# A change to a kernel

A Trainium2 kernel in Tile for eight cores. Each change is traced through the code before it is run; then its result is given, and at the end why.

## The inputs

From the reference program:

~~~python
kernel_name = 'mk_xattn_seq_d1_seqx_r4_669047'
~~~

The reference program's inputs, by name, type and shape, before any split over the cores:

~~~text
x: bfloat16 [32, 256, 320]
ctx_2048: bfloat16 [32, 120, 512]
fside_S_0: bfloat16 [256]
L0_xattn_W_q: bfloat16 [320, 320]
L0_xattn_W_k: bfloat16 [512, 320]
L0_xattn_W_v: bfloat16 [512, 320]
L0_xattn_W_k_ip: bfloat16 [512, 320]
L0_xattn_W_v_ip: bfloat16 [512, 320]
L0_xattn_W_out: bfloat16 [320, 320]
L0_xattn_b_out: bfloat16 [320]
~~~

## The kernel

This version passes the check below.

~~~python
import numpy as np
import concourse.bass as bass
from concourse import mybir
from concourse.kernels.custom_comms.operand import get_peer_info
from concourse.libnrt import PhysicalAddress, logical_to_physical_core_id
AF = mybir.ActivationFunctionType
ALU = mybir.AluOpType
AX = mybir.AxisListType
BF = mybir.dt.bfloat16
F32 = mybir.dt.float32
NB, S, C, T, TX, E, H = 4, 256, 320, 120, 116, 512, 20
def input_shard_spec():
    c = ("core_a", "core_b", "hbm")
    return {"x": (c, None, None), "ctx_2048": (c, None, None)}
def _const_tables():
    p = np.arange(128)
    tab = np.zeros((128, 34), np.float32)
    for hl in range(8):
        tab[:, hl * 4 : 4 + hl * 4] = (p // 16 == hl)[:, None]
    tab[:, 32] = (p % 32) < 16
    tab[:, 33] = (p % 32) >= 16
    return tab
def kernel(tc, ins, outs):
    nc = tc.nc
    x, ctx, fs = ins["x"], ins["ctx_2048"], ins["fside_S_0"]
    wq, wk, wv = ins["L0_xattn_W_q"], ins["L0_xattn_W_k"], ins["L0_xattn_W_v"]
    wki, wvi = ins["L0_xattn_W_k_ip"], ins["L0_xattn_W_v_ip"]
    wo, bo = ins["L0_xattn_W_out"], ins["L0_xattn_b_out"]
    out = outs[0]
    tab_d = nc.inline_tensor(_const_tables(), name="tab")
    ET = mybir.EngineType
    LO, HI = float(2.0**-60), float(2.0**60)
    LS = float(2.0**8)
    with (
        tc.sbuf_pool(name="const", bufs=1) as cp,
        tc.sbuf_pool(name="pp", bufs=12) as ppool,
        tc.sbuf_pool(name="small", bufs=2) as sm,
        tc.psum_pool(name="psS", bufs=2) as psS,
        tc.psum_pool(name="psU", bufs=2) as psU,
        tc.psum_pool(name="psW", bufs=2) as psW,
    ):
        tab = cp.tile([128, 34], F32, name="tabs")
        hm = tab[:, 0:32]
        idn = cp.tile([128, 128], BF, name="idn")
        ones = cp.tile([128, 128], BF, name="ones")
        xs = cp.tile([128, 8, 384], BF, name="xs")
        ctxs = cp.tile([128, NB, E], BF, name="ctxs")
        Wq = cp.tile([128, 3, 384], BF, name="Wq")
        Wk = cp.tile([128, 4, 384], BF, name="Wk")
        Wv = cp.tile([128, 4, C], BF, name="Wv")
        Wki = cp.tile([128, 4, 384], BF, name="Wki")
        Wvi = cp.tile([128, 4, 384], BF, name="Wvi")
        Wo = cp.tile([128, 3, C], BF, name="Wo")
        Wpc = cp.tile([128, NB, C], BF, name="Wpc")
        bob = cp.tile([128, C], BF, name="bob")
        msk = cp.tile([128, 2], BF, name="msk")
        xT = cp.tile([128, NB, 3, S], BF, name="xT")
        qT = cp.tile([128, NB, 3, S], BF, name="qT")
        ctxT = cp.tile([128, NB, 4, T], BF, name="ctxT")
        kE = cp.tile([128, NB, 3, TX], BF, name="kE")
        kO = cp.tile([128, NB, 3, TX], BF, name="kO")
        G = cp.tile([128, NB, T], BF, name="G")
        V = cp.tile([128, NB, H, 21], BF, name="V")
        rnip = cp.tile([128, 16], F32, name="rnip")
        ipx = cp.tile([16, E], BF, name="ipx")
        ipT = cp.tile([128, 4, 16], BF, name="ipT")
        kipb = cp.tile([128, 3, NB, 32], BF, name="kipb")
        vipb = cp.tile([128, 3, NB, 80], BF, name="vipb")
        aip = cp.tile([128, NB, 2, 80], F32, name="aip")
        comb = [cp.tile([128, 2, 512], BF, name=f"comb{i}") for i in range(2)]
        res = cp.tile([128, 8, C], BF, name="res")
        gath = cp.tile([128, NB, 7, 2 * C], BF, name="gath")
        lnb = cp.tile([128, 1], F32, name="lnb")
        lnb2 = cp.tile([128, 1], F32, name="lnb2")
        rmx = cp.tile([128, 2, 2, H], F32, name="rmx")
        rmn = cp.tile([128, 2, 2, H], F32, name="rmn")
        good = cp.tile([128, 4 * H], BF, name="good")
        goodb = cp.tile([128, 4 * H], BF, name="goodb")
        flag = cp.tile([1, 1], F32, name="flag")
        flags = cp.tile([1, 8], F32, name="flags")
        fsum = cp.tile([1, 1], F32, name="fsum")
        fint = cp.tile([1, 1], mybir.dt.int32, name="fint")
        res2 = cp.tile([128, 8, C], BF, name="res2")
        gath2 = cp.tile([128, 7, 8 * C], BF, name="gath2")
        def kview(w):
            return w[:, :].rearrange("(k p) c -> p k c", p=128)
        def load_x(b, eng):
            eng.dma_start(
                out=xs[:, 2 * b : 2 * b + 2, 0:C],
                in_=x[b].rearrange("(st p) c -> p st c", p=128),
            )
        nc.scalar.dma_start(out=ctxs[0:T, 0, :], in_=ctx[0])
        load_x(0, nc.sync)
        nc.scalar.dma_start(out=Wk[:, :, 0:C], in_=kview(wk))
        nc.sync.dma_start(out=Wq[:, 0:2, 0:C], in_=kview(wq[0:256, :]))
        nc.sync.dma_start(out=Wq[0:64, 2, 0:C], in_=wq[256:320, :])
        nc.sync.dma_start(out=tab[:], in_=tab_d[:, :])
        nc.scalar.preload_act_table_set("natural_log_exp_and_others")
        warm = cp.tile([128, 512], BF, name="warm")
        nc.vector.memset(warm[:], 0.0)
        nc.gpsimd.memset(idn[:], 0.0)
        nc.gpsimd.affine_select(
            out=idn[:],
            in_=idn[:],
            compare_op=ALU.not_equal,
            fill=1.0,
            base=0,
            pattern=[[-1, 128]],
            channel_multiplier=1,
        )
        nc.vector.memset(xs[:, 0:2, C:384], 0.0)
        nc.vector.memset(Wk[:, :, C:384], 0.0)
        nc.gpsimd.memset(Wq[:, :, C:384], 0.0)
        nc.gpsimd.memset(Wq[64:128, 2, :], 0.0)
        nc.gpsimd.memset(xs[:, 2:8, C:384], 0.0)
        for b in range(NB):
            nc.sync.dma_start(out=ipx[4 * b : 4 * b + 4, :], in_=ctx[b, TX:T, :])
        nc.sync.dma_start(out=Wki[:, :, 0:C], in_=kview(wki))
        nc.sync.dma_start(out=Wvi[:, :, 0:C], in_=kview(wvi))
        nc.sync.dma_start(out=Wv[:], in_=kview(wv))
        nc.sync.dma_start(out=ctxs[0:T, 1, :], in_=ctx[1])
        load_x(1, nc.sync)
        nc.sync.dma_start(out=Wo[:, 0:2, :], in_=kview(wo[0:256, :]))
        nc.sync.dma_start(out=Wo[0:64, 2, :], in_=wo[256:320, :])
        nc.sync.dma_start(out=msk[:], in_=fs[:].rearrange("(st p) -> p st", p=128))
        for b in range(NB):
            nc.sync.dma_start(out=Wpc[80:81, b, :], in_=bo[:].unsqueeze(0))
        for b in (2, 3):
            nc.sync.dma_start(out=ctxs[0:T, b, :], in_=ctx[b])
            load_x(b, nc.sync)
        nc.gpsimd.memset(ones[:], 1.0)
        nc.gpsimd.memset(lnb[:], float(np.log(0.5)))
        nc.gpsimd.memset(lnb2[:], float(0.5 * np.log(LS)))
        nc.gpsimd.memset(Wki[:, :, C:384], 0.0)
        nc.gpsimd.memset(Wvi[:, :, C:384], 0.0)
        nc.gpsimd.memset(rmx[:], 1.0)
        nc.gpsimd.memset(rmn[:], 1.0)
        nc.gpsimd.memset(vipb[:], 0.0)
        nc.gpsimd.memset(V[:, :, :, 16:17], 1.0)
        for cb in comb:
            nc.gpsimd.memset(cb[:, :, 320:384], 0.0)
            nc.gpsimd.memset(cb[:, :, 464:465], 1.0)
        def wtile(shape, dt, name):
            return psW.tile(shape, dt, name=name, tag="W")
        def prep_ctxT(b):
            ct = wtile([128, 4, 128], BF, "ct")
            for k in range(4):
                nc.tensor.transpose(
                    ct[:, k, 0:T], ctxs[0:T, b, k * 128 : (k + 1) * 128], idn[0:T, 0:T]
                )
            yield
            nc.scalar.copy(ctxT[:, b, :, :], ct[:, :, 0:T])
        def prep_xT(b):
            xt = wtile([128, 3, S], BF, "xt")
            for k in range(3):
                for st in range(2):
                    nc.tensor.transpose(
                        xt[:, k, st * 128 : (st + 1) * 128],
                        xs[:, 2 * b + st, k * 128 : (k + 1) * 128],
                        idn[:],
                    )
            yield
            nc.vector.tensor_copy(xT[:, b, :, :], xt[:])
        def prep_q(b, js, eng="act"):
            qp = wtile([128, 2, S], F32, "qp")
            for i, j in enumerate(js):
                for k in range(3):
                    nc.tensor.matmul(
                        qp[:, i, :],
                        lhsT=Wq[:, k, j * 128 : (j + 1) * 128],
                        rhs=xT[:, b, k, :],
                        start=k == 0,
                        stop=k == 2,
                    )
            yield
            dst = qT[:, b, js[0] : js[-1] + 1, :]
            if eng == "act":
                nc.scalar.mul(dst, qp[:, 0 : len(js), :], 0.25)
            else:
                nc.vector.tensor_scalar(dst, qp[:, 0 : len(js), :], 0.25, None, op0=ALU.mult)
        def prep_kG(b, js=(0, 1, 2), withG=True, split=False):
            kp = wtile([128, 4, 128], F32, "kp")
            n = len(js)
            for i, j in enumerate(js):
                for k in range(4):
                    nc.tensor.matmul(
                        kp[:, i, 0:T],
                        lhsT=Wk[:, k, j * 128 : (j + 1) * 128],
                        rhs=ctxT[:, b, k, :],
                        start=k == 0,
                        stop=k == 3,
                    )
            if withG:
                for k in range(4):
                    nc.tensor.matmul(
                        kp[0:T, 3, 0:T],
                        lhsT=ctxT[:, b, k, :],
                        rhs=ctxT[:, b, k, :],
                        start=k == 0,
                        stop=k == 3,
                    )
            yield
            sj = slice(js[0], js[-1] + 1)
            nc.scalar.mul(kE[:, b, sj, :], kp[:, 0:n, 0:TX], tab[:, 32:33])
            if split:
                nc.vector.tensor_scalar(
                    kO[:, b, sj, :], kp[:, 0:n, 0:TX], tab[:, 33:34], None, op0=ALU.mult
                )
            else:
                nc.scalar.mul(kO[:, b, sj, :], kp[:, 0:n, 0:TX], tab[:, 33:34])
            if withG:
                nc.scalar.copy(G[0:TX, b, :], kp[0:TX, 3, 0:T])
        def prep_vc(b):
            nc.gpsimd.tensor_tensor(
                V[0:TX, b, :, 17:21],
                G[0:TX, b, TX:T].unsqueeze(1).to_broadcast([TX, H, 4]),
                rnip[0:TX, 4 * b : 4 * b + 4].unsqueeze(1).to_broadcast([TX, H, 4]),
                op=ALU.mult,
            )
            yield
        def prep_v(b):
            vp = wtile([128, 512], F32, "vp")
            for k in range(4):
                nc.tensor.matmul(
                    vp[0:TX, 0:C],
                    lhsT=ctxT[:, b, k, 0:TX],
                    rhs=Wv[:, k, :],
                    start=k == 0,
                    stop=k == 3,
                )
            yield
            nc.scalar.copy(
                V[0:TX, b, :, 0:16], vp[0:TX, 0:C].rearrange("p (h d) -> p h d", d=16)
            )
        def prep_rnip():
            junk = sm.tile([16, E], BF, name="junk", bufs=1)
            n2 = sm.tile([16, 1], F32, name="n2", bufs=1)
            nc.scalar.activation(junk[:], ipx[:], AF.Square, accum_out=n2[:])
            nc.vector.tensor_scalar(n2[:], n2[:], 1e-24, float(2.0**24), op0=ALU.max, op1=ALU.mult)
            nc.scalar.activation(n2[:], n2[:], AF.Ln)
            rn = sm.tile([16, 1], F32, name="rn", bufs=1)
            nc.scalar.activation(rn[:], n2[:], AF.Exp, bias=lnb[0:16], scale=-0.5)
            dg = sm.tile([16, 16], F32, name="dg", bufs=1)
            nc.vector.tensor_scalar(
                dg[:], idn[0:16, 0:16], rn[:, 0:1], float(2.0**12), op0=ALU.mult, op1=ALU.mult
            )
            on32 = sm.tile([16, 128], F32, name="on32", bufs=1)
            nc.gpsimd.memset(on32[:], 1.0)
            rp = wtile([128, 512], F32, "rp")
            nc.tensor.matmul(rp[:, 0:16], lhsT=on32[:], rhs=dg[:], start=True, stop=True)
            yield
            nc.vector.tensor_copy(rnip[:], rp[:, 0:16])
        def prep_ipT():
            it = wtile([128, 4, 16], BF, "it")
            for k in range(4):
                nc.tensor.transpose(
                    it[:, k, :], ipx[:, k * 128 : (k + 1) * 128], idn[0:16, 0:16]
                )
            yield
            nc.vector.tensor_copy(ipT[:], it[:])
        def prep_ip(which):
            W = (Wki, Wvi)[which]
            ip = wtile([128, 512], F32, "ip")
            for j in range(3):
                for k in range(4):
                    nc.tensor.matmul(
                        ip[:, j * 16 : (j + 1) * 16],
                        lhsT=W[:, k, j * 128 : (j + 1) * 128],
                        rhs=ipT[:, k, :],
                        start=k == 0,
                        stop=k == 3,
                    )
            yield
            for j in range(3):
                nh = 8 if j < 2 else 4
                dst = (
                    kipb[:, j, :, 0 : 4 * nh]
                    if which == 0
                    else vipb[:, j, :, 32 * j : 32 * j + 4 * nh]
                )
                nc.vector.tensor_tensor(
                    dst.rearrange("p b (h n) -> p b h n", n=4),
                    ip[:, j * 16 : (j + 1) * 16]
                    .rearrange("p (b n) -> p b n", n=4)
                    .unsqueeze(2)
                    .to_broadcast([128, NB, nh, 4]),
                    hm[:, 0 : 4 * nh]
                    .rearrange("p (h n) -> p h n", n=4)
                    .unsqueeze(1)
                    .to_broadcast([128, NB, nh, 4]),
                    op=ALU.mult,
                )
        def prep_wa(b):
            wp = wtile([128, 512], F32, "wp")
            for j in range(3):
                kk = 128 if j < 2 else 64
                nc.tensor.matmul(
                    wp[0:80, 0:C],
                    lhsT=vipb[0:kk, j, b, :],
                    rhs=Wo[0:kk, j, :],
                    start=j == 0,
                    stop=j == 2,
                )
            for st in range(2):
                for j in range(3):
                    n = 32 if j < 2 else 16
                    o = C + st * 80 + j * 32
                    nc.tensor.matmul(
                        wp[:, o : o + n],
                        lhsT=qT[:, b, j, st * 128 : (st + 1) * 128],
                        rhs=kipb[:, j, b, 0:n],
                        start=True,
                        stop=True,
                    )
            yield
            nc.scalar.copy(Wpc[0:80, b, :], wp[0:80, 0:C])
            nc.scalar.copy(
                aip[:, b, :, :], wp[:, C : C + 160].rearrange("p (s f) -> p s f", s=2)
            )
        def heat(n):
            hp = psU.tile([128, 512], F32, name="hp", tag="U")
            for _ in range(n):
                nc.tensor.matmul(
                    hp[:], lhsT=warm[:, 0:128], rhs=warm[:], start=True, stop=True
                )
        Pt, Wt, St, Sp = {}, {}, {}, {}
        def unit_S(b, u):
            sp = psS.tile([128, 2, 2, S], F32, name="sp", tag="S")
            for pr in range(2):
                for i in range(2):
                    slot = 2 * u + i
                    j, rg = slot // 4, 32 * (slot % 4)
                    nc.tensor.matmul(
                        sp[0:TX, i, pr, :],
                        lhsT=(kE, kO)[pr][rg : rg + 32, b, j, :],
                        rhs=qT[rg : rg + 32, b, j, :],
                        start=True,
                        stop=True,
                    )
            Sp[b, u] = sp
        def unit_exp(b, u):
            P = ppool.tile([128, 4, S], BF, name="P")
            nc.scalar.activation(
                P[0:TX].rearrange("p (i r) s -> p i r s", r=2), Sp[b, u][0:TX], AF.Exp
            )
            Pt[b, u] = P
        def unit_U(b, u):
            P = Pt[b, u]
            W = ppool.tile([128, 4, S], BF, name="W")
            for i in range(2):
                up = psU.tile([128, 2, S], F32, name="up", tag="U")
                nc.tensor.matmul(
                    up[0:TX],
                    lhsT=G[0:TX, b, 0:TX],
                    rhs=P[0:TX, 2 * i : 2 * i + 2, :],
                    start=True,
                    stop=True,
                )
                nc.vector.tensor_tensor(
                    W[0:TX, 2 * i : 2 * i + 2, :],
                    up[0:TX],
                    P[0:TX, 2 * i : 2 * i + 2, :],
                    op=ALU.mult,
                )
            Wt[b, u] = W
        def new_stats(b):
            for nm, sh in (("l2", [128, 2, H]), ("lu", [128, 2, 2, H]), ("rq", [128, 2, H]),
                           ("g", [128, 2, H, 4]), ("gm", [128, 2, H]), ("es", [128, 2, H])):
                St[b, nm] = sm.tile(sh, F32, name=nm)
        def pv_mm(b, pv, st, hs):
            sl = slice(st * 128, (st + 1) * 128)
            for h in hs:
                nc.tensor.matmul(
                    pv[:, h * 22 : h * 22 + 21],
                    lhsT=Pt[b, h // 4][0:TX, h % 4, sl],
                    rhs=V[0:TX, b, h, :],
                    start=True,
                    stop=True,
                )
                nc.tensor.matmul(
                    pv[:, h * 22 + 21 : h * 22 + 22],
                    lhsT=Wt[b, h // 4][0:TX, h % 4, sl],
                    rhs=ones[0:TX, 0:1],
                    start=True,
                    stop=True,
                )
        def pv_evac(b, pvv, ss):
            n = ss.stop - ss.start
            l2, lu, rq, g = (St[b, nm] for nm in ("l2", "lu", "rq", "g"))
            l, qf = pvv[:, :, :, 16], pvv[:, :, :, 21]
            rl, uu = lu[:, 0, ss, :], lu[:, 1, ss, :]
            nc.scalar.activation(l2[:, ss, :], l, AF.Square, scale=1e-12)
            nc.vector.reciprocal(rl, l)
            nc.vector.tensor_tensor(uu, qf, l2[:, ss, :], op=ALU.max)
            nc.scalar.activation(rq[:, ss, :], uu, AF.Ln, scale=LS)
            nc.scalar.activation(rq[:, ss, :], rq[:, ss, :], AF.Exp, bias=lnb2[:], scale=-0.5)
            nc.vector.tensor_tensor(
                comb[b % 2][:, ss, 0:C].rearrange("p s (h d) -> p s h d", d=16),
                pvv[:, :, :, 0:16],
                rl.unsqueeze(3).to_broadcast([128, n, H, 16]),
                op=ALU.mult,
            )
            nc.vector.tensor_tensor(
                g[:, ss],
                pvv[:, :, :, 17:21],
                rq[:, ss, :].unsqueeze(3).to_broadcast([128, n, H, 4]),
                op=ALU.mult,
            )
        def fin_pv(b, st):
            if st == 0:
                new_stats(b)
            pv = wtile([128, 512], F32, "pv")
            pv_mm(b, pv, st, range(H))
            yield
            pv_evac(
                b,
                pv[:, 0:440].rearrange("p (s h e) -> p s h e", s=1, e=22),
                slice(st, st + 1),
            )
        def check_acc(b):
            lu = St[b, "lu"]
            nc.vector.tensor_tensor(rmx[:], rmx[:], lu[:], op=ALU.max)
            nc.vector.tensor_tensor(rmn[:], rmn[:], lu[:], op=ALU.min)
        def check_task(b):
            yield
            check_acc(b)
        def fin_ch1(b, eng):
            g, gm = St[b, "g"], St[b, "gm"]
            gf = g[:].rearrange("p s h n -> p s (h n)")
            eng.tensor_tensor(gf, gf, aip[:, b, :, :], op=ALU.add)
            yield
            nc.vector.tensor_reduce(gm[:], g[:], axis=AX.X, op=ALU.max)
            eng.tensor_tensor(
                g[:], g[:], gm[:].unsqueeze(3).to_broadcast([128, 2, H, 4]), op=ALU.subtract
            )
        def fin_ch2(b, eng):
            g, es = St[b, "g"], St[b, "es"]
            yield
            nc.scalar.activation(g[:], g[:], AF.Exp)
            nc.vector.tensor_reduce(es[:], g[:], axis=AX.X, op=ALU.add)
            nc.vector.reciprocal(es[:], es[:])
            eng.tensor_tensor(
                es[:], es[:], msk[:].unsqueeze(2).to_broadcast([128, 2, H]), op=ALU.mult
            )
            eng.tensor_tensor(
                comb[b % 2][:, :, 384:464].rearrange("p s (h n) -> p s h n", n=4),
                g[:],
                es[:].unsqueeze(3).to_broadcast([128, 2, H, 4]),
                op=ALU.mult,
            )
        def fin_tpA(b):
            cb = comb[b % 2]
            tp = wtile([128, 2, 3, 128], BF, "tpA")
            for st in range(2):
                for k in range(3):
                    nc.tensor.transpose(
                        tp[:, st, k, :], cb[:, st, k * 128 : (k + 1) * 128], idn[:]
                    )
            yield
            ts = sm.tile([128, 2, 3, 128], BF, name="tsA")
            nc.vector.tensor_copy(ts[:], tp[:])
            St[b, "tsA"] = ts
        def fin_tpB(b):
            cb = comb[b % 2]
            tp = wtile([128, 2, 128], BF, "tpB")
            for st in range(2):
                nc.tensor.transpose(tp[0:81, st, :], cb[:, st, 384:465], idn[:])
            yield
            ts = sm.tile([128, 2, 128], BF, name="tsB")
            nc.vector.tensor_copy(ts[0:81], tp[0:81])
            St[b, "tsB"] = ts
        def fp_res(b, st, fp):
            for k in range(3):
                n = min(128, C - k * 128)
                nc.tensor.matmul(
                    fp[:, k * 128 : k * 128 + n],
                    lhsT=xT[:, b, k, st * 128 : (st + 1) * 128],
                    rhs=idn[:, 0:n],
                    start=k == 0,
                    stop=False,
                )
        def fp_text(b, st, fp):
            for k in range(3):
                kk = 128 if k < 2 else 64
                nc.tensor.matmul(
                    fp[:, 0:C],
                    lhsT=St[b, "tsA"][0:kk, st, k, :],
                    rhs=Wo[0:kk, k, :],
                    start=False,
                    stop=False,
                )
        def fp_ip(b, st, fp):
            nc.tensor.matmul(
                fp[:, 0:C],
                lhsT=St[b, "tsB"][0:81, st, :],
                rhs=Wpc[0:81, b, :],
                start=False,
                stop=True,
            )
        def fin_fp(b, st, dst=None):
            dst = res if dst is None else dst
            fp = wtile([128, 512], F32, "fp")
            fp_res(b, st, fp)
            fp_text(b, st, fp)
            fp_ip(b, st, fp)
            yield
            nc.scalar.copy(dst[:, 2 * b + st, :], fp[:, 0:C])
        groups = [list(range(8))]
        def phys_of(arm, r):
            lg = arm.logical - arm.logical % 8 + r
            ph = logical_to_physical_core_id(lg, arm.node_id_4, trn_type="TRN2")
            return PhysicalAddress.from_phys(ph, node_id=arm.node_id_4)
        def exchange(cc, sem, slots, mine, store):
            for arm in tc.SwitchCoreId([ET.Pool, ET.SP], n=128):
                rank = arm.logical % 8
                root = phys_of(arm, 0)
                if rank == 0:
                    total = 0
                    for r in range(1, 8):
                        src = phys_of(arm, r)
                        total += bin(get_peer_info(src, root).peer_dma_mask).count("1")
                    cc.wait_entry_barrier(synchronizes=[slots])
                    cc.wait_inc(sem, total, acquire=[slots])
                    store()
                else:
                    peer = get_peer_info(arm.pa, root)
                    cc.remote_dma(
                        slots[:, rank - 1, :],
                        mine,
                        remote_sem=sem,
                        pid=peer.peer_pid,
                        routing_id=peer.peer_routing_id,
                        dma_engine_mask=peer.peer_dma_mask,
                    )
        def send(cc, b):
            def store():
                ob = out.rearrange("(r b) (st p) c -> b p r st c", b=NB, p=128)[b]
                nc.sync.dma_start(out=ob[:, 0], in_=res[:, 2 * b : 2 * b + 2, :])
                for r in range(1, 8):
                    nc.sync.dma_start(
                        out=ob[:, r],
                        in_=gath[:, b, r - 1, :].rearrange("p (st c) -> p st c", c=C),
                    )
            exchange(
                cc,
                cc.sems[b],
                gath[:, b],
                res[:, 2 * b : 2 * b + 2, :].rearrange("p s c -> p (s c)"),
                store,
            )
            yield
        def check_send(cc):
            nc.gpsimd.tensor_scalar(
                good[:], rmx[:].rearrange("p a s h -> p (a s h)"), HI, None, op0=ALU.is_le
            )
            nc.gpsimd.tensor_scalar(
                goodb[:], rmn[:].rearrange("p a s h -> p (a s h)"), LO, None, op0=ALU.is_ge
            )
            nc.gpsimd.tensor_tensor(good[:], good[:], goodb[:], op=ALU.mult)
            cq = wtile([128, 512], F32, "cq")
            nc.tensor.matmul(
                cq[0:1, 0 : 4 * H], lhsT=ones[:, 0:1], rhs=good[:], start=True, stop=True
            )
            nc.vector.tensor_reduce(flag[:], cq[0:1, 0 : 4 * H], axis=AX.X, op=ALU.add)
            cc.remote_dma_broadcast_einops(
                flags[:], flag[:], remote_sem=cc.sems[NB], repeat="R p f -> S p (R f)"
            )
        def check_recv(cc):
            cc.wait_inc(cc.sems[NB], 16, acquire=[flags[:]])
            nc.vector.tensor_reduce(fsum[:], flags[:], axis=AX.X, op=ALU.add)
            nc.vector.tensor_copy(fint[:], fsum[:])
        def run(t):
            for _ in t:
                pass
        def exact_P(b, u):
            P = ppool.tile([128, 4, S], BF, name="P")
            for st in range(2):
                sl = slice(st * 128, (st + 1) * 128)
                sp = psS.tile([128, 2, 512], F32, name="spx", tag="S")
                for i in range(2):
                    slot = 2 * u + i
                    j, rg = slot // 4, 32 * (slot % 4)
                    for pr in range(2):
                        nc.tensor.matmul(
                            sp[:, i, pr * TX : (pr + 1) * TX],
                            lhsT=qT[rg : rg + 32, b, j, sl],
                            rhs=(kE, kO)[pr][rg : rg + 32, b, j, :],
                            start=True,
                            stop=True,
                        )
                spv = sp[:, :, 0 : 2 * TX].rearrange("p i (r t) -> p i r t", t=TX)
                nm = sm.tile([128, 2, 2], F32, name="nm")
                nc.vector.tensor_reduce(nm[:], spv, axis=AX.X, op=ALU.max)
                nc.vector.tensor_scalar(nm[:], nm[:], -1.0, None, op0=ALU.mult)
                Px = sm.tile([128, 4, TX], BF, name="Px")
                for i in range(2):
                    for r in range(2):
                        nc.scalar.activation(
                            Px[:, 2 * i + r, :], spv[:, i, r, :], AF.Exp, bias=nm[:, i, r : r + 1]
                        )
                pt = wtile([128, 4, 128], BF, "pt")
                for h in range(4):
                    nc.tensor.transpose(pt[0:TX, h, :], Px[:, h, :], idn[:])
                nc.vector.tensor_copy(P[0:TX, :, sl], pt[0:TX])
            Pt[b, u] = P
        def exact_path(cc):
            for b in range(NB):
                for u in range(5):
                    exact_P(b, u)
                    unit_U(b, u)
                for t in (
                    fin_pv(b, 0),
                    fin_pv(b, 1),
                    fin_ch1(b, nc.vector),
                    fin_ch2(b, nc.vector),
                    fin_tpA(b),
                    fin_tpB(b),
                    fin_fp(b, 0, res2),
                    fin_fp(b, 1, res2),
                ):
                    run(t)
            def store():
                ob = out.rearrange("(r b) (st p) c -> p r (b st) c", b=NB, p=128)
                nc.sync.dma_start(out=ob[:, 0], in_=res2[:])
                for r in range(1, 8):
                    nc.sync.dma_start(
                        out=ob[:, r],
                        in_=gath2[:, r - 1, :].rearrange("p (q c) -> p q c", c=C),
                    )
            exchange(
                cc,
                cc.sems[NB + 1],
                gath2[:],
                res2[:].rearrange("p q c -> p (q c)"),
                store,
            )
        pre, post = {}, {}
        def add(n, t):
            post.setdefault(n, []).append(t)
        add(1, prep_rnip())
        add(1, prep_ipT())
        add(1, prep_vc(0))
        add(2, prep_ip(0))
        add(2, prep_v(0))
        add(3, prep_ip(1))
        add(4, prep_wa(0))
        for b in range(1, NB):
            n0 = 5 * (b - 1)
            add(n0, prep_ctxT(b))
            add(n0 + 1, prep_xT(b))
            add(n0 + 2, prep_kG(b))
            add(n0 + 2, prep_q(b, (0, 1)))
            add(n0 + 3, prep_vc(b))
            add(n0 + 3, prep_q(b, (2,)))
            add(n0 + 3, prep_v(b))
            add(n0 + 4, prep_wa(b))
        LAST = NB - 1
        with tc.collective(
            replica_groups=groups, shared_outs=[gath[:], gath2[:], flags[:]], sems=NB + 2
        ) as cc:
            for b in range(LAST):
                n0 = 5 * (b + 1)
                fast = b == LAST - 1
                eng = nc.vector if fast else nc.gpsimd
                add(n0, fin_pv(b, 0))
                add(n0 + (0 if fast else 1), fin_pv(b, 1))
                add(n0 + (1 if fast else 2), fin_ch1(b, eng))
                add(n0 + (1 if fast else 2), fin_tpA(b))
                add(n0 + (2 if fast else 3), fin_ch2(b, eng))
                add(n0 + (3 if fast else 4), check_task(b))
                add(n0 + (3 if fast else 4), fin_tpB(b))
                add(n0 + (3 if fast else 5), fin_fp(b, 0))
                add(n0 + (4 if fast else 6), fin_fp(b, 1))
                add(n0 + (4 if fast else 6), send(cc, b))
            with tc.manual_schedule(engines={ET.PE, ET.Activation, ET.DVE}):
                U = [(n // 5, n % 5) for n in range(5 * NB)]
                heat(7)
                run(prep_ctxT(0))
                run(prep_xT(0))
                heat(1)
                run(prep_kG(0, (0,), True, True))
                run(prep_q(0, (0,), "dve"))
                heat(1)
                unit_S(*U[0])
                unit_S(*U[1])
                unit_exp(*U[0])
                run(prep_kG(0, (1, 2), False))
                run(prep_q(0, (1, 2), "dve"))
                pv3 = None
                for n in range(5 * NB):
                    if n + 2 < 5 * NB:
                        unit_S(*U[n + 2])
                    if n + 1 < 5 * NB:
                        unit_exp(*U[n + 1])
                    unit_U(*U[n])
                    for t in post.get(n, []):
                        run(t)
                    if n >= 5 * NB - 2:
                        if pv3 is None:
                            new_stats(LAST)
                            pv3 = psS.tile([128, 2, 512], F32, name="pv3", tag="S")
                            hs = range(0, 12)
                        else:
                            hs = range(12, 16)
                        for st in range(2):
                            pv_mm(LAST, pv3[:, st, :], st, hs)
                fp3 = psS.tile([128, 2, 512], F32, name="fp3", tag="S")
                for st in range(2):
                    pv_mm(LAST, pv3[:, st, :], st, range(16, 20))
                for st in range(2):
                    fp_res(LAST, st, fp3[:, st, :])
                pv_evac(
                    LAST,
                    pv3[:, :, 0:440].rearrange("p s (h e) -> p s h e", e=22),
                    slice(0, 2),
                )
                run(fin_ch1(LAST, nc.vector))
                run(fin_tpA(LAST))
                run(fin_ch2(LAST, nc.vector))
                run(fin_tpB(LAST))
                check_acc(LAST)
                for st in range(2):
                    fp_text(LAST, st, fp3[:, st, :])
                for st in range(2):
                    fp_ip(LAST, st, fp3[:, st, :])
                nc.scalar.copy(res[:, 2 * LAST, :], fp3[:, 0, 0:C])
                nc.vector.tensor_copy(res[:, 2 * LAST + 1, :], fp3[:, 1, 0:C])
                run(send(cc, LAST))
                check_send(cc)
            check_recv(cc)
            v = nc.values_load(fint[0:1, 0:1])
            with tc.If(v < 8 * 128 * 4 * H):
                exact_path(cc)
~~~

## The check

Each version is built for the chip and then run in the instruction-level simulator with its race detector on. The run must end, and the outputs must be finite and agree with the reference within bounds. A version can fail by a data race, a semaphore race, a deadlock, NaN or inf, wrong values, a read of memory that it has not written, or a refusal by the build. The simulator fills memory that was never written with NaN and refuses most reads of bytes that still belong to an earlier tile. Tile gives a tile its slot at its first write; tiles of one tag take their slots in the order in which the code first writes them, while other ready work may be reordered; a deadlock over slots is found when the kernel is built.

## Change 1, to the kernel above

~~~diff
--- before.py
+++ after.py
@@ -80,7 +80,8 @@
         flags = cp.tile([1, 8], F32, name="flags")
         fsum = cp.tile([1, 1], F32, name="fsum")
         fint = cp.tile([1, 1], mybir.dt.int32, name="fint")
-        res2 = cp.tile([128, 8, C], BF, name="res2")
+        xsf = xs[:].rearrange("p q c -> p (q c)")[:, 0 : 8 * C]
+        res2 = xsf.rearrange("p (q c) -> p q c", c=C)
         gath2 = cp.tile([128, 7, 8 * C], BF, name="gath2")
         def kview(w):
             return w[:, :].rearrange("(k p) c -> p k c", p=128)
@@ -139,6 +140,7 @@
         nc.gpsimd.memset(V[:, :, :, 16:17], 1.0)
         for cb in comb:
             nc.gpsimd.memset(cb[:, :, 320:384], 0.0)
+            nc.gpsimd.memset(cb[:, :, 465:512], 0.0)
             nc.gpsimd.memset(cb[:, :, 464:465], 1.0)
         def wtile(shape, dt, name):
             return psW.tile(shape, dt, name=name, tag="W")
@@ -246,6 +248,7 @@
             )
             on32 = sm.tile([16, 128], F32, name="on32", bufs=1)
             nc.gpsimd.memset(on32[:], 1.0)
+            yield
             rp = wtile([128, 512], F32, "rp")
             nc.tensor.matmul(rp[:, 0:16], lhsT=on32[:], rhs=dg[:], start=True, stop=True)
             yield
@@ -392,6 +395,7 @@
             nc.scalar.activation(l2[:, ss, :], l, AF.Square, scale=1e-12)
             nc.vector.reciprocal(rl, l)
             nc.vector.tensor_tensor(uu, qf, l2[:, ss, :], op=ALU.max)
+            yield
             nc.scalar.activation(rq[:, ss, :], uu, AF.Ln, scale=LS)
             nc.scalar.activation(rq[:, ss, :], rq[:, ss, :], AF.Exp, bias=lnb2[:], scale=-0.5)
             nc.vector.tensor_tensor(
@@ -412,7 +416,7 @@
             pv = wtile([128, 512], F32, "pv")
             pv_mm(b, pv, st, range(H))
             yield
-            pv_evac(
+            yield from pv_evac(
                 b,
                 pv[:, 0:440].rearrange("p (s h e) -> p s h e", s=1, e=22),
                 slice(st, st + 1),
@@ -435,7 +439,6 @@
             )
         def fin_ch2(b, eng):
             g, es = St[b, "g"], St[b, "es"]
-            yield
             nc.scalar.activation(g[:], g[:], AF.Exp)
             nc.vector.tensor_reduce(es[:], g[:], axis=AX.X, op=ALU.add)
             nc.vector.reciprocal(es[:], es[:])
@@ -448,6 +451,21 @@
                 es[:].unsqueeze(3).to_broadcast([128, 2, H, 4]),
                 op=ALU.mult,
             )
+            yield
+        def fin_tp(b):
+            cb = comb[b % 2]
+            tp = wtile([128, 2, 4, 128], BF, "tp")
+            for st in range(2):
+                for k in range(3):
+                    nc.tensor.transpose(
+                        tp[:, st, k, :], cb[:, st, k * 128 : (k + 1) * 128], idn[:]
+                    )
+                nc.tensor.transpose(tp[:, st, 3, :], cb[:, st, 384:512], idn[:])
+            yield
+            ts = sm.tile([128, 2, 4, 128], BF, name="ts")
+            nc.vector.tensor_copy(ts[:], tp[:])
+            St[b, "tsA"] = ts[:, :, 0:3, :]
+            St[b, "tsB"] = ts[:, :, 3, :]
         def fin_tpA(b):
             cb = comb[b % 2]
             tp = wtile([128, 2, 3, 128], BF, "tpA")
@@ -621,7 +639,7 @@
                     run(t)
             def store():
                 ob = out.rearrange("(r b) (st p) c -> p r (b st) c", b=NB, p=128)
-                nc.sync.dma_start(out=ob[:, 0], in_=res2[:])
+                nc.sync.dma_start(out=ob[:, 0], in_=res2)
                 for r in range(1, 8):
                     nc.sync.dma_start(
                         out=ob[:, r],
@@ -631,29 +649,33 @@
                 cc,
                 cc.sems[NB + 1],
                 gath2[:],
-                res2[:].rearrange("p q c -> p (q c)"),
+                xsf,
                 store,
             )
-        pre, post = {}, {}
-        def add(n, t):
-            post.setdefault(n, []).append(t)
-        add(1, prep_rnip())
-        add(1, prep_ipT())
-        add(1, prep_vc(0))
-        add(2, prep_ip(0))
-        add(2, prep_v(0))
-        add(3, prep_ip(1))
-        add(4, prep_wa(0))
-        for b in range(1, NB):
+        ev = {}
+        def add(t, *slots):
+            for n, ph in slots:
+                ev.setdefault((n, ph), []).append(t)
+        def phase(n, ph):
+            for t in ev.get((n, ph), []):
+                next(t, None)
+        def pe(t, n, *more):
+            add(t, (n, "C"), (n + 1, "B"), *more)
+        add(prep_rnip(), (1, "B"), (2, "C"), (3, "B"))
+        pe(prep_ipT(), 2)
+        pe(prep_ip(0), 3)
+        pe(prep_ip(1), 4)
+        for b in range(NB):
             n0 = 5 * (b - 1)
-            add(n0, prep_ctxT(b))
-            add(n0 + 1, prep_xT(b))
-            add(n0 + 2, prep_kG(b))
-            add(n0 + 2, prep_q(b, (0, 1)))
-            add(n0 + 3, prep_vc(b))
-            add(n0 + 3, prep_q(b, (2,)))
-            add(n0 + 3, prep_v(b))
-            add(n0 + 4, prep_wa(b))
+            if b > 0:
+                pe(prep_ctxT(b), max(n0 - 1, 0))
+                pe(prep_xT(b), max(n0, 1))
+                pe(prep_kG(b), n0 + 1)
+                pe(prep_q(b, (0, 1)), n0 + 1)
+                pe(prep_q(b, (2,)), n0 + 3)
+            add(prep_vc(b), (n0 + 6 if b else 3, "B"))
+            pe(prep_v(b), n0 + 3 if b else 1)
+            pe(prep_wa(b), n0 + 4 if b else 5)
         LAST = NB - 1
         with tc.collective(
             replica_groups=groups, shared_outs=[gath[:], gath2[:], flags[:]], sems=NB + 2
@@ -662,16 +684,22 @@
                 n0 = 5 * (b + 1)
                 fast = b == LAST - 1
                 eng = nc.vector if fast else nc.gpsimd
-                add(n0, fin_pv(b, 0))
-                add(n0 + (0 if fast else 1), fin_pv(b, 1))
-                add(n0 + (1 if fast else 2), fin_ch1(b, eng))
-                add(n0 + (1 if fast else 2), fin_tpA(b))
-                add(n0 + (2 if fast else 3), fin_ch2(b, eng))
-                add(n0 + (3 if fast else 4), check_task(b))
-                add(n0 + (3 if fast else 4), fin_tpB(b))
-                add(n0 + (3 if fast else 5), fin_fp(b, 0))
-                add(n0 + (4 if fast else 6), fin_fp(b, 1))
-                add(n0 + (4 if fast else 6), send(cc, b))
+                add(fin_pv(b, 0), (n0, "C"), (n0 + 1, "A"), (n0 + 1, "B"))
+                m = n0 if fast else n0 + 2
+                add(fin_pv(b, 1), (m, "C"), (m + 1, "A"), (m + 1, "B"))
+                m += 1
+                ch1 = fin_ch1(b, eng)
+                add(ch1, (m, "B"), (m if fast else m + 1, "B"))
+                m += 1 if fast else 2
+                add(fin_ch2(b, eng), (m, "B"))
+                add(check_task(b), (m, "B"), (m, "B"))
+                m += 1
+                pe(fin_tp(b), m)
+                m += 1
+                pe(fin_fp(b, 0), m)
+                m += 0 if fast else 1
+                pe(fin_fp(b, 1), m)
+                add(send(cc, b), (m + 1, "B"))
             with tc.manual_schedule(engines={ET.PE, ET.Activation, ET.DVE}):
                 U = [(n // 5, n % 5) for n in range(5 * NB)]
                 heat(7)
@@ -688,13 +716,14 @@
                 run(prep_q(0, (1, 2), "dve"))
                 pv3 = None
                 for n in range(5 * NB):
+                    phase(n, "A")
+                    if n + 1 < 5 * NB:
+                        unit_exp(*U[n + 1])
                     if n + 2 < 5 * NB:
                         unit_S(*U[n + 2])
-                    if n + 1 < 5 * NB:
-                        unit_exp(*U[n + 1])
                     unit_U(*U[n])
-                    for t in post.get(n, []):
-                        run(t)
+                    phase(n, "B")
+                    phase(n, "C")
                     if n >= 5 * NB - 2:
                         if pv3 is None:
                             new_stats(LAST)
@@ -704,15 +733,19 @@
                             hs = range(12, 16)
                         for st in range(2):
                             pv_mm(LAST, pv3[:, st, :], st, hs)
+                for ph in "ABC":
+                    phase(5 * NB, ph)
                 fp3 = psS.tile([128, 2, 512], F32, name="fp3", tag="S")
                 for st in range(2):
                     pv_mm(LAST, pv3[:, st, :], st, range(16, 20))
                 for st in range(2):
                     fp_res(LAST, st, fp3[:, st, :])
-                pv_evac(
-                    LAST,
-                    pv3[:, :, 0:440].rearrange("p s (h e) -> p s h e", e=22),
-                    slice(0, 2),
+                run(
+                    pv_evac(
+                        LAST,
+                        pv3[:, :, 0:440].rearrange("p s (h e) -> p s h e", e=22),
+                        slice(0, 2),
+                    )
                 )
                 run(fin_ch1(LAST, nc.vector))
                 run(fin_tpA(LAST))
~~~

### Trace

1. Hunks in order.
 - `res2` becomes a view of `xs` (columns 0 to 2559 of 3072).
 - `comb` gains a memset of columns 465:512.
 - `prep_rnip` gains a yield before its `rp` tile (tag W).
 - `pv_evac` becomes a generator with one yield, and `fin_pv` delegates to it.
 - `fin_ch2` moves its yield to the end.
 - `fin_tp` replaces tpA/tpB for b = 0 to 2 with one W tile.
 - The store and exchange of the exact path use `res2` and `xsf`.
 - `post` becomes `ev`, keyed by (n, phase). `pe(t, n)` puts the first step in (n, "C") and the second in (n+1, "B").
 - The fin tasks are re-timed.
 - The loop runs A, exp, S, U, B, C, then one extra trip of phases at 20.
 - The final `pv_evac` is wrapped in `run`.

2. `res2` over `xs`: 8·320 = 2560 elements lie inside 8·384 = 3072, and the view `res2` has shape [128, 8, 320]. `xs` is last read by the transposes of `prep_xT`, and `exact_path` reads xT, qT, kE and kO but never xs. `fin_fp(b, st, res2)` indexes `dst[:, 2 * b + st, :]`, which works on a view. Writing it after those reads is a tracked WAR on one tile, so this is closed. Space shrinks by 5120 bytes per partition.

3. `comb` and `fin_tp`: the transpose reads `cb[:, st, 384:512]`. Columns 384:464 come from `fin_ch2`, 464 from the memset of 1.0, and 465:512 from the new memset. tp holds 2·4·128·2 bytes = 2048, one bank. `St[b, "tsB"]` is `ts[:, :, 3, :]`, and `fp_ip` indexes it `[0:81, st, :]`, which is legal. Closed for the shapes.

4. The swap of S and exp: `unit_exp(*U[n + 1])` reads an sp tile issued one trip earlier (U[0] and U[1] before the loop), so it exists under its key. The sp slot wanted by `unit_S(n+2)` is released by exp(n), one trip back. This order needs nothing later.

5. The new table for the first trips, with b=1 (n0=0):
 - ctxT(1): C0, B1.
 - xT(1): `max(n0, 1)` = 1, so C1, B2.
 - kG(1): C1, B2.
 - q(1,(0,1)): `n0 + 1` = 1, so C1, B2.
 - v(0): C1, B2.
 - q(1,(2,)) and v(1): C3, B4.
 - ip(0): C3, B4. ip(1): C4, B5.
 - wa(1): C4, B5.
 - ctxT(2): C4, B5.

6. Does q(1,(0,1)) find its operand? In C1 it issues `rhs=xT[:, b, k, :]` with b=1. The only write of that slice, `nc.vector.tensor_copy(xT[:, b, :, :], xt[:])`, sits after prep_xT's yield and so is issued in B2. The read precedes the first write of those bytes in code order, so Tile sees a WAR instead of a RAW. If the kernel reached the simulator, this matmul would read never-written xT. For b=2 xT evacuates in B6 and q runs in C6, so only b=1 suffers.

7. Does wa(1) find vipb? It reads `vipb[0:kk, j, b, :]` in C4, but `prep_ip(1)` writes vipb in B5. It would get the zeros of the memset, which is finite and wrong. wa(0) is at C5, after B5, and is fine.

8. Now the W slots: `psW` has bufs=2, and every `wtile` shares tag "W". C1 opens vp, xt, kp and qp, all of whose second steps lie in B2. vp is freed by an ACT copy. Before it on ACT in trip 2 is only `unit_exp` of U[3], whose sp was issued in trip 1 ahead of C1, so kp gets vp's slot. qp then wants a slot. xt's copy is on DVE behind unit_U(2)'s multiply, whose matmul on PE lies after qp. kp is freed by ACT alone (kE, kO, G), so qp could take that slot if any free slot serves. C1 thus blocks under a strict rotation but need not under a free pool; it does not decide alone.

9. C3 opens ip, qp and vp. ip's evacuation is on DVE behind unit_U(4), while qp's `nc.scalar.mul` is on ACT. The same conditional answer applies. C2 opens rp and it, which is two and fits.

10. A middle trip, C5. `pe(prep_wa(b), n0 + 4 if b else 5)` puts wa(0) in C5, B6. `pe(prep_xT(b), max(n0, 1))` for b=2 (n0=5) puts xT(2) in C5, B6. For b=0, `add(fin_pv(b, 0), (n0, "C"), (n0 + 1, "A"), (n0 + 1, "B"))` with n0=5 gives C5, A6, B6. In insertion order the W tiles are wp, xt, pv: three first writes on PE with two slots.

11. Can pv obtain either slot? wp is freed by `nc.scalar.copy(Wpc[0:80, b, :], ...)` and the aip copy, both ACT in B6. xt is freed by the DVE copy in B6. But trip 6 starts with `phase(n, "A")`, which issues the first half of `pv_evac`: on ACT `nc.scalar.activation(l2[:, ss, :], l, AF.Square, ...)`, on DVE `nc.vector.reciprocal(rl, l)`. Both read pv and stand ahead of the B6 copies on their engines.

12. The cycle: PE's pv matmul waits for a slot of wp or xt. wp's release waits for ACT copies behind the Square. xt's release waits for a DVE copy behind the reciprocal. Square and reciprocal wait for pv. `tc.manual_schedule(engines={ET.PE, ET.Activation, ET.DVE})` covers exactly these three engines, so written order is kept and no reordering rescues it. Slot choice does not matter here, since both holders are stuck.

13. Did the former code have this? There each task was `run` to its end, so a W tile's evacuation was issued before the next tile's first write. The split at yields, plus a phase A reading pv before B, is what creates the cycle.

14. Remaining places: `check_task` uses two B steps in one trip, and `next(t, None)` tolerates exhaustion. vc(0) in (3,"B") follows rnip's copy and ipT in insertion order. The drain runs phases at 20. No earlier failure appears there.

15. Weighing: three faults follow from the printed lines. The unwritten xT read and the stale vipb need a run; the slot cycle at C5/A6 is met while the kernel is built, whichever free slot is chosen. The forecast is a deadlock over the W slots, with the read of unwritten xT as the runner-up.

Verdict before the run: it deadlocks (chance of passing: 2 in 100).

### Result

The version deadlocked.

~~~text
concourse.bass_interp.DeadlockException: Deadlock detected!
Tile pv_523 (needed by I-524, InstMatmult from kernel.py::376) is waiting for a slot of tag 'W' of pool 'psW' (bufs=2); all of that tag's slots are held by wp_500, xt_510.
If the tiles on a line above must be live at the same time, raise bufs= for their tag or give some of them another tag.
Core 0, ins I-525, InstMatmult from kernel.py::383 deadlocked waiting for instruction I-524, InstMatmult from kernel.py::376 to start in instruction I-525
Core 0, ins I-526, InstMatmult from kernel.py::376 deadlocked waiting for instruction I-525, InstMatmult from kernel.py::383 to start in instruction I-526
Core 0, ins I-526, InstMatmult from kernel.py::376 deadlocked waiting for instruction I-524, InstMatmult from kernel.py::376 to start in instruction I-526
Core 0, ins I-527, InstMatmult from kernel.py::383 deadlocked waiting for instruction I-525, InstMatmult from kernel.py::383 to start in instruction I-527
Core 0, ins I-527, InstMatmult from kernel.py::383 deadlocked waiting for instruction I-526, InstMatmult from kernel.py::376 to start in instruction I-527
Core 0, ins I-528, InstMatmult from kernel.py::376 deadlocked waiting for instruction I-525, InstMatmult from kernel.py::383 to start in instruction I-528
Core 0, ins I-528, InstMatmult from kernel.py::376 deadlocked waiting for instruction I-524, InstMatmult from kernel.py::376 to start in instruction I-528
Core 0, ins I-528, InstMatmult from kernel.py::376 deadlocked waiting for instruction I-526, InstMatmult from kernels/tile_own_6
~~~

## Trying a fix

Steps 10 to 12: pv_523, needed by I-524, finds both slots of tag 'W' (psW, bufs=2) held by wp_500 and xt_510. The printed table also opens three or more in C1, C3, C4, C11, C13. Repair: at most two held tiles, plus the producer orders of steps 6 and 7.

~~~diff
--- before.py
+++ after.py
@@ -662,4 +662,6 @@
         def pe(t, n, *more):
             add(t, (n, "C"), (n + 1, "B"), *more)
+        def now(t, n):
+            add(t, (n, "R"), (n, "R"))
         add(prep_rnip(), (1, "B"), (2, "C"), (3, "B"))
         pe(prep_ipT(), 2)
@@ -670,11 +672,11 @@
             if b > 0:
                 pe(prep_ctxT(b), max(n0 - 1, 0))
-                pe(prep_xT(b), max(n0, 1))
+                pe(prep_xT(b), n0)
                 pe(prep_kG(b), n0 + 1)
                 pe(prep_q(b, (0, 1)), n0 + 1)
                 pe(prep_q(b, (2,)), n0 + 3)
             add(prep_vc(b), (n0 + 6 if b else 3, "B"))
-            pe(prep_v(b), n0 + 3 if b else 1)
-            pe(prep_wa(b), n0 + 4 if b else 5)
+            (pe if b == 2 else now)(prep_v(b), n0 + 3 if b else 1)
+            (pe if b > 1 else now)(prep_wa(b), max(n0 + 4, 5))
         LAST = NB - 1
         with tc.collective(
@@ -695,5 +697,5 @@
                 add(check_task(b), (m, "B"), (m, "B"))
                 m += 1
-                pe(fin_tp(b), m)
+                (pe if b else now)(fin_tp(b), m)
                 m += 1
                 pe(fin_fp(b, 0), m)
@@ -724,4 +726,5 @@
                     unit_U(*U[n])
                     phase(n, "B")
+                    phase(n, "R")
                     phase(n, "C")
                     if n >= 5 * NB - 2:
~~~

Phase R runs after all B evacuations and finishes each tile before C, so it leaves no slot held. No C phase then opens more than two W tiles. xT(1) is copied in B1 before q reads it in C1, and vipb is written in B5 before wa(0) and wa(1) in R5. P and W lifetimes stay within 12 buffers, and SBUF and PSUM totals are unchanged. A fault hidden in the view of xs or the sends is the remaining risk; a pass is likely. Chance of passing: 86 in 100.

The patched version passed the check.

The run confirms that the patched version builds and meets the bounds; it was not run on a chip. For the check the patch cures the fault: `prep_wa(0)` ends before C5 opens its two tiles. It gives up the staging of v(0), v(1), v(3), wa(0), wa(1) and `fin_tp(0)`. The bound of two held tiles is sufficient, not required: the build had passed C1, C3 and C4. No hunk was tested alone.

## Why change 1 failed

The rule comes from the code and the message: for a tile that waits for a slot, at least one holder's release must not stand, on its own engine, behind an instruction that depends on the waiting tile or on anything queued on PE after its first write. In the passing kernel `run(t)` finished each task before the next opened a W tile, and that protected these lines.

On a chip. The build stops while the instructions are being ordered, so no program exists and nothing reaches a chip.

The trace in hindsight. The forecast was right, and steps 10 to 12 decided it. The doubts of steps 8 and 9 are settled: the build passed C1 and C3 and stopped at C5, so the third and fourth tiles there found slots. The faults of steps 6 and 7 were never run by themselves. The patched version has neither: `pe(prep_xT(b), n0)` puts the write of xT(1) in B1, before the query matmul of C1, and wa(1) runs in R5, after `prep_ip(1)` ends in B5.

To carry over. When tasks sharing a small PSUM tag are split at yields under a manual schedule, list for each trip the tiles opened and check, engine by engine, that for each waiting tile at least one holder's evacuation is issued before every instruction that needs the waiting tile or anything queued after its first write on PE.
